# A change to a kernel

A Trainium2 kernel in raw Bass. Each change is traced through the code before it is run; then its result is given, and at the end why.

## The inputs

From the reference program:

~~~python
kernel_name = 'mk_conv_seq_d2_conv_nchw128_r4_8f1e76'
~~~

The reference program's inputs, by name, type and shape:

~~~text
x: float32 [8, 32, 32, 32]
L0_conv_ln1_g: float32 [32]
L0_conv_ln1_b: float32 [32]
L0_conv_scale: float32 [1]
L0_conv_q1: float32 [32, 32, 1, 1]
L0_conv_q3: float32 [32, 32, 3, 3]
L0_conv_k1: float32 [32, 32, 1, 1]
L0_conv_k3: float32 [32, 32, 3, 3]
L0_conv_v1: float32 [32, 32, 1, 1]
L0_conv_v3: float32 [32, 32, 3, 3]
L0_conv_o_w: float32 [32, 32, 1, 1]
L0_conv_ln2_g: float32 [32]
L0_conv_ln2_b: float32 [32]
L0_conv_g1: float32 [64, 32, 1, 1]
L0_conv_g3: float32 [64, 64, 3, 3]
L0_conv_i1: float32 [64, 32, 1, 1]
L0_conv_i3: float32 [64, 64, 3, 3]
L0_conv_r1: float32 [32, 64, 1, 1]
L1_conv_conv1_w: float32 [32, 32, 3, 3]
L1_conv_conv1_b: float32 [32]
L1_conv_conv2_w: float32 [32, 32, 3, 3]
L1_conv_conv2_b: float32 [32]
L1_conv_mask_w: float32 [32, 32, 3, 3]
L1_conv_mask_b: float32 [32]
L1_conv_q_w: float32 [32, 32, 1, 1]
L1_conv_q_b: float32 [32]
L1_conv_k_w: float32 [32, 32, 1, 1]
L1_conv_k_b: float32 [32]
L1_conv_v_w: float32 [32, 32, 1, 1]
L1_conv_v_b: float32 [32]
~~~

## The kernel

This version passes the check below. Parts that the changes do not touch are left out, as marked.

~~~python
from contextlib import ExitStack
import concourse.bass as bass
from concourse import mybir
F32 = mybir.dt.float32
BF16 = mybir.dt.bfloat16
ALU = mybir.AluOpType
ACT = mybir.ActivationFunctionType
AX = mybir.AxisListType
P = 128
B, C, H, W = 8, 32, 32, 32
PAIRS = B // 2
R = P // C
RH = H // R
BLK = RH * W
PW = W + 2
PLANE = (H + 2) * W
D = 4
EC = 64
EPS = 1e-5
SLOPE = 0.2
BANK = 512
TH, TW = 4, 8
KH, KW = TH + 2, TW + 2
KEYS = KH * KW
TA, TB = RH // TH, W // TW
UNITS = 2 * TA * TB
UPB = UNITS // 2
KSLOT = 64
GI_BANKS = (1, 3, 2, 0)
K_EQ, K_HEAD, K_SELJ, K_AVG, K_ID, K_WIN = 0, 32, 160, 164, 292, 420
# ... lines 31 to 37 stand in the diff
    def at(self, pair, k):
        assert k or self.start, self.sem
        return pair * self.per_pair + (k + self.start)
    def before(self, pair):
        return self.at(pair, 0)
    def done(self, pair):
        return self.at(pair, self.per_pair)
def build(nc, x, shape_consts, vectors, w1_qkv, w3_qkv, w1_gi, w3_gi, conv_w, l1_qkv, r1_t, out):
    with ExitStack() as ctx:
        def sb(name, shape, dt=F32):
            return ctx.enter_context(nc.sbuf_tensor(name, shape, dt))
# ... lines 49 to 51 left out
        def signal(name, per_pair, start=0):
            signals.append(Signal(sem(name), per_pair, start))
            return signals[-1]
        ps = ctx.enter_context(nc.psum_tensor("ps", [P, 8, BANK], F32))
        kc = sb("kc", [P, K_END])
        vec = sb("vec", [P, V_END])
# ... lines 58 to 61 left out
        w_conv = sb("w_conv", [P, 3, 3, C])
# ... lines 63 to 68 left out
        win_bf = sb("win_bf", [P, UPB * KEYS], BF16)
        inv_scale = sb("inv_scale", [P, 1])
        half_bm = sb("half_bm", [P, 1])
        ones = sb("ones", [P, 2 * BLK])
        neg_half = sb("neg_half", [P, 2 * RH])
        x_norm = sb("x_norm", [P, 2, BLK])
        x_res = sb("x_res", [P, 2, BLK])
        x1 = sb("x1", [P, 2, BLK])
        x2 = sb("x2", [P, 2, BLK])
# ... lines 78 to 86 stand in the diff
        sh_in = sb("sh_in", [P, 2, PLANE])
        ln_c, ln_d, ln_q = [[sb(f"{t}_{n}", [P, 2 * RH, W]) for n in (1, 2)] for t in ("ln_c", "ln_d", "ln_q")]
        ln_s = [sb(f"ln_s_{n}", [P, 4, 2 * RH]) for n in (1, 2)]
        qk_t = sb("qk_t", [P, 2, BANK])
        v4 = sb("v4", [P, 2, BLK])
        sc_m = sb("sc_m", [P, 2 * D, C])
        sc_d = sb("sc_d", [P, 2 * D])
        sm = sb("sm", [P, 4, 2 * D])
        mix_p = sb("mix_p", [P, 2, D, C])
        mix_s = sb("mix_s", [P, 2, C])
        mix = sb("mix", [P, 2, R, C])
# ... lines 98 to 107 stand in the diff
        xm = sb("xm", [P, 2, RH + 2, PW])
        q_bd = sb("q_bd", [P, UNITS, R, TH * TW])
        k_h = sb("k_h", [P, 2, RH + 2, PW])
        xw = sb("xw", [P, UNITS, KEYS])
        v_t = sb("v_t", [P, UNITS // 2, P])
        prob = sb("prob", [P, UNITS, KSLOT])
        wsm = sb("wsm", [P, 3, UNITS])
        p_t = sb("p_t", [P, UNITS // 2 * R, 2, TH * TW])
        out1 = sb("out1", [P, 2 * BLK])
        res = sb("res", [P, 2 * BLK])
        pv = sb("pv", [P, 2 * BLK])
        dif = sb("dif", [P, 2 * BLK])
# ... lines 120 to 129 left out
        planes_by = {n: {e: signal(f"{n}_planes_{e}", 16 * R // 2 if e == "dma" else 1, start=1)
# ... lines 131 to 137 left out
        g_score = signal("score_steps", 11)
        g_rep = signal("scores_by_head", 1)
        g_pexp = signal("head_exp", 1)
        g_y = signal("attn_out_in_psum", 1, start=1)
        g_x1 = signal("x1_done", 1)
        g_i = signal("gate_info_in_psum", 4, start=1)
        g_gelu = signal("gelu_done", 4)
        g_gi = signal("gated", 4, start=1)
        g_r1 = signal("r1_in_psum", 1, start=1)
# ... lines 147 to 159 stand in the diff
        g_th = signal("tanh_done", 1)
        g_xm = signal("masked_steps", 2, start=1)
        g_halo = signal("halo_copied", 1)
        g_q = signal("q_in_psum", 1)
        g_k = signal("k_in_psum", 1)
        g_v = signal("v_in_psum", 1, start=1)
        g_q_sb = signal("q_in_sbuf", 4)
        g_k_sb = signal("k_in_sbuf", 2)
        g_v_sb = signal("v_in_sbuf", 2)
# ... lines 169 to 185 left out
        def conv1_bank(early):
            return 0 if early else 4
        def average_bank(early):
            return 2 if early else 5
        def mask_bank(early):
            return 3 if early else 6
        def conv2_bank(early):
            return 1 if early else 7
        def flat(t):
            return t.rearrange("p i m -> p (i m)")
        def plane(t):
            return t[:, :, :].rearrange("p i (y x) -> p i y x", x=W)
        def shift_copies(copy, src, planes, s, row_blocks):
            cut_left, cut_right = max(1 - s, 0), max(s - 1, 0)
            n = W - cut_left - cut_right
            for r in row_blocks:
                ins = copy(plane(planes)[C * s:C * s + C, :, 1 + RH * r:1 + RH * r + RH, cut_left:cut_left + n],
                           src[C * r:C * r + C, :, :].rearrange("p i (y x) -> p i y x", x=W)
                           [:, :, :, cut_right:cut_right + n])
            return ins
# ... lines 206 to 208 left out
        def _(sp):
            def load(dst, loaded, pair):
                sp.dma_start(flat(dst[:, :, :]).unsqueeze(1), x_dram[:, bass.ts(pair, 1), :])\
                  .then_inc(loaded.sem, 16)
            load(x_norm, g_xn, 0)
            sp.dma_start(vec[:, :], vectors).then_inc(s_vec, 16)
# ... lines 215 to 217 left out
            sp.dma_start(w_conv[0:3 * C, :, :, :], conv_w).then_inc(s_diag, 16)
            for r in range(R):
# ... lines 220 to 225 left out
            def ln1_planes(pair):
                sp.wait_ge(g_v4.sem, g_v4.before(pair))
                sp.wait_ge(g_ln[0].sem, g_ln[0].done(pair))
                for r in range(R // 2):
                    start = (1 + RH * r) * W
                    sp.dma_start(sh_ln1[C:2 * C, :, start:start + BLK], ln1_out[C * r:C * r + C])\
                      .then_inc(planes_by["ln1"]["dma"].sem, 16)
            def store(pair):
                alone(sp)
                sp.wait_ge(g_fin.sem, g_fin.done(pair))
                sp.dma_start(out_dram[:, bass.ts(pair, 1), :], flat(out_s[:, :, :]).unsqueeze(1))\
# ... lines 237 to 269 left out
        @block.gpsimd
        def _(pool):
            nc.gpsimd.memset(neg_half[:, :], -0.5).then_inc(s_zero, 1)
            nc.gpsimd.memset(ones[:, :], 1.0).then_inc(s_zero, 1)
            def clear(t, done=s_zero):
                nc.gpsimd.memset(t[:], 0.0).then_inc(done, 1)
            def rstd(n, pair):
                g, rs = g_ln[n], g_rs[n]
                pool.wait_ge(g.sem, g.at(pair, 5))
# ... lines 279 to 295 stand in the diff
                pool.wait_ge(g_fin.sem, g_fin.before(pair))
                nc.gpsimd.tensor_tensor(omm[:, :], ones[:, :], msk[:, :], ALU.subtract).then_inc(g.sem, 1)
                pool.wait_ge(g_o1.sem, g_o1.done(pair))
                pool.wait_ge(g_x2.sem, g_x2.done(pair))
                nc.gpsimd.tensor_tensor(res[:, :], out1[:, :], flat(x2[:, :, :]), ALU.add).then_inc(g.sem, 1)
                pool.wait_ge(g.sem, g.at(pair, 1))
                nc.gpsimd.tensor_tensor(dif[:, :], omm[:, :], out1[:, :], ALU.mult).then_inc(g.sem, 1)
                pool.wait_ge(g.sem, g.at(pair, 3))
                nc.gpsimd.tensor_tensor(res[:, :], res[:, :], dif[:, :], ALU.subtract).then_inc(g.sem, 1)
            def final(pair):
                g = g_fin
                pool.wait_ge(g_pv_sb.sem, g_pv_sb.done(pair))
                nc.gpsimd.tensor_tensor(dif[:, :], pv[:, :], omm[:, :], ALU.mult).then_inc(g.sem, 1)
                pool.wait_ge(g.sem, g.at(pair, 1))
                pool.wait_ge(g_out.sem, g_out.before(pair))
                nc.gpsimd.tensor_tensor(flat(out_s[:, :, :]), dif[:, :], res[:, :], ALU.add).then_inc(g.sem, 1)
            def step(pair, norm):
                residual(pair)
                if norm:
# ... lines 315 to 321 stand in the diff
            rstd(0, 0)
            clear(sh_ln2)
            clear(sh_x2)
            clear(sh_in)
            rstd(0, 1)
            clear(xm)
            clear(q_bd, s_late)
            clear(prob, s_late)
            clear(p_t, s_late)
            rstd(1, 0)
            rstd(0, 2)
# ... lines 333 to 346 stand in the diff
        def _(act):
            act.dma_start(w1a[:, :], w1_qkv).then_inc(s_w, 16)
            act.dma_start(w3a[:, :, :, :], w3_qkv).then_inc(s_w, 16)
            act.dma_start(kc[:, :], shape_consts).then_inc(s_consts, 16)
            def squares(n, pair):
                g, sq = g_ln[n], g_sq[n]
                act.wait_ge(g.sem, g.at(pair, 2))
                nc.scalar.activation(ln_q[n][:, :, :], ln_c[n][:, :, :], ACT.Square).then_inc(sq.sem, 1)
            def act_copy(o, i):
                return nc.scalar.activation(o, i, ACT.Copy)
            def planes(name, src, dst, src_ready, reader, pair):
                act.wait_ge(src_ready.sem, src_ready.done(pair))
                act.wait_ge(reader.sem, reader.before(pair))
                shift_copies(act_copy, src, dst, 1, range(R // 2, R) if name == "ln1" else (R - 1,))
                shift_copies(act_copy, src, dst, 2, range(R)).then_inc(planes_by[name]["act"].sem, 1)
            def qk_t_evac(pair, i):
                act.wait_ge(g_qkt.sem, g_qkt.at(pair, i + 1))
                act.wait_ge(g_gram.sem, g_gram.before(pair))
                nc.scalar.activation(qk_t[:, i, :], ps[:, i, :], ACT.Copy).then_inc(g_qkt_sb.sem, 1)
            def v4_evac(pair):
                act.wait_ge(g_v4.sem, g_v4.done(pair))
                act.wait_ge(g_y.sem, g_y.before(pair))
                nc.scalar.activation(v4[:, :, :].rearrange("p i m -> p (i m)"), ps[:, 2, :], ACT.Copy)\
                  .then_inc(g_v4_sb.sem, 1)
            def load_exp_table():
                nc.scalar.activation(table_in[:, :], vec[:, V_SCALE:V_SCALE + 1], ACT.Exp)
            def head_exp(pair):
                act.wait_ge(g_score.sem, g_score.at(pair, 5))
                nc.scalar.activation(sm[:, 2, :], sm[:, 1, :], ACT.Exp).then_inc(g_pexp.sem, 1)
            def gelu(pair, n):
# ... lines 377 to 387 stand in the diff
                act.wait_ge(g_res.sem, g_res.before(pair))
                nc.scalar.activation(th[:, :], ps[:, mask_bank(early), :], ACT.Tanh, bias=half_bm[:, 0:1], scale=0.5)\
                  .then_inc(g_th.sem, 1)
            def out1_evac(pair, early=False):
                act.wait_ge(g_c2.sem, g_c2.done(pair))
                act.wait_ge(g_res.sem, g_res.before(pair))
                nc.scalar.activation(out1[:, :], ps[:, conv2_bank(early), :], ACT.Identity,
                                     bias=vec[:, V_BC2:V_BC2 + 1])\
                  .then_inc(g_o1.sem, 1)
            def q_evac(pair):
                act.wait_ge(g_q.sem, g_q.done(pair))
                act.wait_ge(g_s.sem, g_s.before(pair))
                for r in range(R // 2):
                    rows = slice(C * r, C * r + C)
                    nc.scalar.activation(q_bd[rows, :, r, :],
                                         ps[rows, 4, :].rearrange("p (u m) -> p u m", u=UNITS), ACT.Identity,
                                         bias=vec[rows, V_BQ:V_BQ + 1]).then_inc(g_q_sb.sem, 1)
            def k_evac(pair):
                act.wait_ge(g_k.sem, g_k.done(pair))
                for i in range(2):
                    nc.scalar.activation(k_h[:, i, :, :].rearrange("p y x -> p (y x)"),
                                         ps[:, 5 + i, 0:(RH + 2) * PW], ACT.Identity,
                                         bias=vec[:, V_BK:V_BK + 1]).then_inc(g_k_sb.sem, 1)
            def key_windows(pair):
                act.wait_ge(g_halo.sem, g_halo.done(pair))
                act.wait_ge(g_v.sem, g_v.before(pair))
                for ia in range(2 * TA):
                    i, a = ia // TA, ia % TA
                    for b in range(TB):
                        ins = nc.scalar.activation(
                            xw[:, TB * ia + b, :].rearrange("p (y x) -> p y x", x=KW),
                            xm[:, i, TH * a:TH * a + KH, TW * b:TW * b + KW], ACT.Copy)
                    ins.then_inc(g_xw.sem, 1)
# ... lines 421 to 425 left out
            def probs_t(pair):
                act.wait_ge(g_pv.sem, g_pv.before(pair))
                for t in range(2):
                    act.wait_ge(g_t.sem, g_t.at(pair, t + 1))
                    for h in range(2):
                        rows = slice(KSLOT * h, KSLOT * h + KSLOT)
                        nc.scalar.activation(p_t[rows, 4 * R * t:4 * R * t + 4 * R, h, :],
                                             ps[rows, (7, 4)[t], :].rearrange("p (q m) -> p q m", m=TH * TW),
                                             ACT.Copy).then_inc(g_t_sb.sem, 1)
            def pv_evac(pair):
                act.wait_ge(g_pv.sem, g_pv.done(pair))
                act.wait_ge(g_fin.sem, g_fin.before(pair))
                nc.scalar.activation(pv[:, :], ps[:, 5, :], ACT.Identity, bias=vec[:, V_BV:V_BV + 1])\
                  .then_inc(g_pv_sb.sem, 1)
            def ln1_planes(pair):
                planes("ln1", ln1_out, sh_ln1, g_ln[0], g_v4, pair)
            def ln2_planes(pair):
                planes("ln2", ln2_out, sh_ln2, g_ln[1], g_i, pair)
# ... lines 444 to 456 stand in the diff
                tanh_mask(pair)
                head_exp(pair + 2)
                q_evac(pair)
                k_evac(pair)
                out1_evac(pair)
                key_windows(pair)
                if norm:
                    squares(0, pair + 3)
                window_exp(pair)
# ... lines 466 to 495 left out
            gelu(0, 2)
            gelu(0, 3)
            x2_planes(0)
            ln1_planes(2)
            act.wait_ge(s_wready, W_ALL)
            act.wait_ge(s_late, 5)
            with act.Fori(0, PAIRS - 3) as pair:
                step(pair, True)
            step(PAIRS - 3, False)
# ... lines 505 to 511 stand in the diff
            out1_evac(but_last)
            gelu(last, 0)
            gelu(last, 1)
            q_evac(but_last)
            k_evac(but_last)
            gelu(last, 2)
            gelu(last, 3)
# ... lines 519 to 525 stand in the diff
            pv_evac(but_last)
            q_evac(last)
            k_evac(last)
            key_windows(last)
            window_exp(last)
            out1_evac(last, True)
            probs_t(last)
        @block.vector
        def _(dve):
            for t in (w_bd, w_r1, w_conv, ps[:, 0, 0:12 * C], ps[:, 2, 0:3 * C]):
# ... lines 536 to 545 left out
            def other_constants():
# ... lines 547 to 549 left out
                nc.vector.reciprocal(inv_scale[:, :], vec[:, V_SCALE:V_SCALE + 1]).then_inc(s_wready, 1)
                nc.vector.tensor_scalar(half_bm[:, :], vec[:, V_BM:V_BM + 1], 0.5, None, ALU.mult)\
# ... lines 552 to 559 left out
            def ln_per_row(n, k):
                return ln_s[n][:, k, :].unsqueeze(2).broadcast_to([P, 2 * RH, W])
            def ln_per_col(k):
                return vec[:, V_LN + W * k:V_LN + W * k + W].unsqueeze(1).broadcast_to([P, 2 * RH, W])
            def ln_center(n, src, pair):
                g = g_ln[n]
                x3 = src.rearrange("p i (y x) -> p (i y) x", x=W)
                nc.vector.reduce_sum(ln_s[n][:, 0, :], x3, AX.X).then_inc(g.sem, 1)
                dve.wait_ge(g.sem, g.at(pair, 1))
                nc.vector.scalar_tensor_tensor(out=ln_c[n][:, :, :], in0=ln_per_row(n, 0), scalar=1.0 / W, in1=x3,
                                               op0=ALU.mult, op1=ALU.subtract).then_inc(g.sem, 1)
                dve.wait_ge(g.sem, g.at(pair, 2))
                nc.vector.tensor_tensor(ln_d[n][:, :, :], ln_c[n][:, :, :], ln_per_col(2 * n), ALU.mult)\
                  .then_inc(g.sem, 1)
            def ln_var(n, pair):
# ... lines 575 to 578 left out
                nc.vector.tensor_scalar(ln_s[n][:, 2, :], ln_s[n][:, 1, :], 1.0 / W, EPS, ALU.mult, ALU.add)\
                  .then_inc(g.sem, 1)
            def ln_apply(n, dst, name, pair):
                g, rs = g_ln[n], g_rs[n]
                dve.wait_ge(rs.sem, rs.done(pair))
                nc.vector.tensor_tensor(ln_d[n][:, :, :], ln_d[n][:, :, :], ln_per_row(n, 3), ALU.mult)\
                  .then_inc(g.sem, 1)
                dve.wait_ge(g.sem, g.at(pair, 6))
                planes_read(name, pair)
                nc.vector.tensor_tensor(dst[:, :, :].rearrange("p i (y x) -> p (i y) x", x=W),
                                        ln_per_col(2 * n + 1), ln_d[n][:, :, :], ALU.subtract).then_inc(g.sem, 1)
            def planes_read(name, pair):
                for engine, g in planes_by[name].items():
                    if engine != "dve":
                        dve.wait_ge(g.sem, g.before(pair))
            def planes(name, src, dst, src_ready, reader, pair):
                dve.wait_ge(src_ready.sem, src_ready.done(pair))
                dve.wait_ge(reader.sem, reader.before(pair))
                if name == "ln1":
                    shift_copies(nc.vector.tensor_copy, src, dst, 3, range(R))
                else:
                    shift_copies(nc.vector.tensor_copy, src, dst, 1, range(R - 1))
                shift_copies(nc.vector.tensor_copy, src, dst, 0, range(R)).then_inc(planes_by[name]["dve"].sem, 1)
# ... lines 602 to 604 left out
            def ln1_apply(pair):
                ln_apply(0, ln1_out, "ln1", pair)
                planes("ln1", ln1_out, sh_ln1, g_ln[0], g_v4, pair)
            sm3 = [sm[:, k, :].rearrange("p (i e) -> p i e", e=D) for k in range(3)]
            def per_image(col):
                return sm[:, 3, col:col + 2].unsqueeze(2).broadcast_to([P, 2, D])
            def head_scores(pair):
                g = g_score
                dve.wait_ge(g_gram.sem, g_gram.done(pair))
                eq = kc[:, K_EQ:K_EQ + C].unsqueeze(1).broadcast_to([P, 2 * D, C])
                nc.vector.tensor_tensor(sc_m[:, :, :], ps[:, 3, 0:2 * P].rearrange("p (e c) -> p e c", c=C),
                                        eq, ALU.mult).then_inc(g.sem, 1)
                dve.wait_ge(g.sem, g.at(pair, 1))
                nc.vector.reduce_sum(sc_d[:, :], sc_m[:, :, :], AX.X).then_inc(g.sem, 1)
            def head_max(pair):
                g = g_score
                dve.wait_ge(g_rep.sem, g_rep.done(pair))
                nc.vector.tensor_scalar(sm[:, 0, :], ps[:, 3, 2 * P:2 * P + 2 * D], inv_scale[:, 0:1], None,
                                        ALU.mult).then_inc(g.sem, 1)
# ... lines 624 to 626 left out
                nc.vector.tensor_tensor(sm3[1], sm3[0], per_image(0), ALU.subtract).then_inc(g.sem, 1)
            def head_mix(pair):
# ... lines 629 to 634 left out
                nc.vector.tensor_tensor(sm3[0], sm3[2], per_image(4), ALU.mult).then_inc(g.sem, 1)
                dve.wait_ge(g.sem, g.at(pair, 8))
                for i in range(2):
                    p_b = sm[:, 0, D * i:D * i + D].unsqueeze(2).broadcast_to([P, D, C])
                    ow = vec[:, V_OW:V_OW + D * C].rearrange("p (e o) -> p e o", o=C)
                    mul = nc.vector.tensor_tensor(mix_p[:, i, :, :], ow, p_b, ALU.mult)
# ... lines 641 to 645 left out
                sel = kc[:, K_SELJ:K_SELJ + R].unsqueeze(2).broadcast_to([P, R, C])
                for i in range(2):
                    mul = nc.vector.tensor_tensor(mix[:, i, :, :], sel,
                                                  mix_s[:, i, :].unsqueeze(1).broadcast_to([P, R, C]), ALU.mult)
                mul.then_inc(g.sem, 1)
            def ln2_center(pair):
                dve.wait_ge(g_y.sem, g_y.done(pair))
                dve.wait_ge(g_x.sem, g_x.done(pair))
                nc.vector.tensor_tensor(flat(x1[:, :, :]), ps[:, 3, :], flat(x_res[:, :, :]), ALU.add)\
# ... lines 655 to 657 left out
            def ln2_apply(pair):
                ln_apply(1, ln2_out, "ln2", pair)
                planes("ln2", ln2_out, sh_ln2, g_ln[1], g_i, pair)
            def gated(pair, n):
                dve.wait_ge(g_gelu.sem, g_gelu.at(pair, n + 1))
                dve.wait_ge(g_r1.sem, g_r1.before(pair))
                nc.vector.tensor_tensor(gi[EC * (n % 2):EC * (n % 2) + EC, n // 2, :], ps[EC:P, GI_BANKS[n], :],
                                        gate[EC:P, n, :], ALU.mult).then_inc(g_gi.sem, 1)
            def x2_sum(pair):
                dve.wait_ge(g_r1.sem, g_r1.done(pair))
                dve.wait_ge(g_res.sem, g_res.before(pair))
                planes_read("x2", pair)
                nc.vector.tensor_tensor(flat(x2[:, :, :]), ps[:, 1, :], flat(x1[:, :, :]), ALU.add)\
                  .then_inc(g_x2.sem, 1)
            def inorm(pair, early=False):
                g = g_in
                dve.wait_ge(g_c1.sem, g_c1.done(pair))
                dve.wait_ge(g_avg.sem, g_avg.before(pair))
                for i in range(2):
                    ins = nc.vector.bn_stats(st6[:, i, :], ps[:, conv1_bank(early), BLK * i:BLK * i + BLK])
                ins.then_inc(g.sem, 1)
                dve.wait_ge(g.sem, g.at(pair, 1))
                nc.vector.memset(inorm_v[:, I_WAIT, :], 0.0)
                for i in range(2):
                    ins = nc.vector.bn_aggr(st[:, i, :], st6[:, i, :])
                ins.then_inc(g.sem, 1)
                dve.wait_ge(g.sem, g.at(pair, 2))
                nc.vector.tensor_scalar(inorm_v[:, I_BLOCK_VAR, :], st[:, :, 1], EPS, None, ALU.add)\
                  .then_inc(g.sem, 1)
            def inorm_mean(pair, early=False):
                g = g_in
                dve.wait_ge(g_avg.sem, g_avg.at(pair, 1))
                nc.vector.tensor_tensor(inorm_v[:, I_SHIFT, :], st[:, :, 0], ps[:, average_bank(early), 0:2],
                                        ALU.subtract)\
                  .then_inc(g.sem, 1)
                nc.vector.tensor_scalar(inorm_v[:, I_MEAN, :], ps[:, average_bank(early), 0:2],
                                        vec[:, V_BC1:V_BC1 + 1], None, ALU.add)\
                  .then_inc(g.sem, 1)
                dve.wait_ge(g.sem, g.at(pair, 4))
                for i in range(2):
                    shift = inorm_v[:, I_SHIFT, i:i + 1]
                    ins = nc.vector.scalar_tensor_tensor(
# ... lines 700 to 738 stand in the diff
                                        act_in[:, :, :].rearrange("p i (y x) -> p i y x", x=W), ALU.mult)\
                  .then_inc(g_xm.sem, 1)
                dve.wait_ge(g_xm.sem, g_xm.at(pair, 2))
                for r in range(R - 1):
                    nc.vector.tensor_copy(xm[C * r + C:C * r + 2 * C, :, 0, :], xm[C * r:C * r + C, :, RH, :])
                    ins = nc.vector.tensor_copy(xm[C * r:C * r + C, :, RH + 1, :],
                                                xm[C * r + C:C * r + 2 * C, :, 1, :])
                ins.then_inc(g_halo.sem, 1)
            def q_evac(pair):
                dve.wait_ge(g_q.sem, g_q.done(pair))
                dve.wait_ge(g_s.sem, g_s.before(pair))
                for r in range(R // 2, R):
                    rows = slice(C * r, C * r + C)
                    nc.vector.tensor_scalar(q_bd[rows, :, r, :],
                                            ps[rows, 4, :].rearrange("p (u m) -> p u m", u=UNITS),
                                            vec[rows, V_BQ:V_BQ + 1], None, ALU.add).then_inc(g_q_sb.sem, 1)
            def v_evac(pair):
                dve.wait_ge(g_v.sem, g_v.done(pair))
                dve.wait_ge(g_pv.sem, g_pv.before(pair))
# ... lines 758 to 760 left out
            def window_softmax(pair):
                g = g_sm
                dve.wait_ge(g_t.sem, g_t.before(pair))
                for h in range(2):
# ... lines 765 to 769 left out
                    nc.vector.tensor_tensor(prob[:, units, 0:KEYS], sims, wsm[:, 0, units].unsqueeze(2)
                                            .broadcast_to([P, UPB, KEYS]), ALU.subtract).then_inc(g.sem, 1)
            def window_probs(pair):
                g = g_sm
                for h in range(2):
# ... lines 775 to 780 left out
                    nc.vector.tensor_tensor(prob[:, units, 0:KEYS], prob[:, units, 0:KEYS], wsm[:, 2, units]
                                            .unsqueeze(2).broadcast_to([P, UPB, KEYS]), ALU.mult)\
                      .then_inc(g.sem, 1)
            def final(pair):
                g = g_fin
                dve.wait_ge(g_fin.sem, g_fin.before(pair))
                dve.wait_ge(g_res.sem, g_res.done(pair))
                dve.wait_ge(g_pv.sem, g_pv.done(pair))
                nc.vector.scalar_tensor_tensor(out=dif[:, :], in0=ps[:, 5, :], scalar=vec[:, V_BV:V_BV + 1],
                                               in1=omm[:, :], op0=ALU.add, op1=ALU.mult).then_inc(g.sem, 1)
                dve.wait_ge(g.sem, g.at(pair, 1))
                dve.wait_ge(g_out.sem, g_out.before(pair))
                nc.vector.tensor_tensor(flat(out_s[:, :, :]), dif[:, :], res[:, :], ALU.add).then_inc(g.sem, 1)
            def x2_all(pair):
                x2_sum(pair)
                planes("x2", x2, sh_x2, g_x2, g_c1, pair)
            def step(pair, norm):
                ln2_center(pair + 1)
# ... lines 799 to 811 stand in the diff
                q_evac(pair)
                if norm:
                    ln1_center(pair + 3)
                window_softmax(pair)
                if norm:
                    ln_var(0, pair + 3)
                v_evac(pair)
                window_probs(pair)
                if norm:
# ... lines 821 to 839 left out
            planes("ln1", ln1_out, sh_ln1, g_ln[0], g_v4, 1)
# ... lines 841 to 852 left out
            gated(0, 2)
            gated(0, 3)
            x2_all(0)
            ln1_apply(2)
            with dve.Fori(0, PAIRS - 3) as pair:
                step(pair, True)
            step(PAIRS - 3, False)
            but_last, last = PAIRS - 2, PAIRS - 1
            ln2_center(last)
# ... lines 862 to 873 stand in the diff
            q_evac(but_last)
            gated(last, 2)
            gated(last, 3)
            x2_all(last)
# ... lines 878 to 890 stand in the diff
            window_probs(last)
            v_evac(last)
            final(last)
        @block.tensor
        def _(pe):
            pe.wait_ge(s_w, 64)
            pe.wait_ge(s_zero_bd, 5)
            for d in range(2):
                for m in range(2):
# ... lines 900 to 903 left out
            for s in range(3):
                mm = nc.tensor.matmul(ps[C * s:C * s + C, 2, 0:3 * C], w1a[:, 2 * C:3 * C], w3a[:, s, 2, :],
                                      start=True, stop=True)
            mm.then_inc(s_fold, 1)
            for m in range(2):
                for s in range(3):
                    mm = nc.tensor.matmul(ps[C * s:C * s + C, 1, 3 * EC * m:3 * EC * m + 3 * EC],
                                          w1b[:, C * m:C * m + C], w3b[:, s, m, :], start=True, stop=True)
            mm.then_inc(s_fold, 1)
            def block_conv(planes, bank, weight):
                for dy in range(3):
                    for r in range(R):
                        mm = nc.tensor.matmul(ps[C * r:C * r + C, bank, :], weight(dy),
                                              plane(planes)[:, :, RH * r + dy:RH * r + dy + RH, 0:W],
                                              start=(dy == 0), stop=(dy == 2))
                return mm
            def planes_ready(name, pair):
                for g in planes_by[name].values():
                    pe.wait_ge(g.sem, g.done(pair))
            def qk(pair, i, halves=(0, 1)):
                planes_ready("ln1", pair)
                if i == 1 and not is_first(pair):
                    pe.wait_ge(g_x2.sem, g_x2.before(pair - 1))
                for h in halves:
                    for d in range(0, D, 2):
                        to = ps[:, i, 2 * P * h:2 * P * h + 2 * P]\
                            .rearrange("p (m d c) -> p d m c", m=2, d=D)[:, d:d + 2, :, :]
                        for dy in range(3):
                            at = W * (H // 2 * h + dy) + d
                            mm = nc.tensor.matmul(to, sh_ln1[:, i, at:at + D * P - D + 1:D],
                                                  w_qk[:, dy, :, :, :].rearrange("p d m c -> p (d m c)"),
                                                  start=(dy == 0), stop=(dy == 2), skip_group_check=True)
                if 1 in halves:
                    mm.then_inc(g_qkt.sem, 1)
            def v_by_head(pair):
                xs = plane(sh_ln1)
                for dy in range(3):
                    for d in range(D):
                        mm = nc.tensor.matmul(ps[C * d:C * d + C, 2, :], w_v[:, dy, :],
                                              xs[:, :, dy:dy + H, d:d + W - D + 1:D],
                                              start=(dy == 0), stop=(dy == 2))
                mm.then_inc(g_v4.sem, 1)
            def gram(pair):
                if not is_first(pair):
                    pe.wait_ge(g_x1.sem, g_x1.done(pair - 1))
                for i in range(2):
                    pe.wait_ge(g_qkt_sb.sem, g_qkt_sb.at(pair, i + 1))
                    t = qk_t[:, i, :].rearrange("p (h m k) -> p h m k", h=2, m=2)
                    for h in range(2):
                        mm = nc.tensor.matmul(ps[:, 3, P * i:P * i + P], t[:, h, 1, :], t[:, h, 0, :],
                                              start=(h == 0), stop=(h == 1))
                mm.then_inc(g_gram.sem, 1)
# ... lines 956 to 959 left out
            def attn_out(pair):
                pe.wait_ge(g_score.sem, g_score.done(pair))
                pe.wait_ge(g_v4_sb.sem, g_v4_sb.done(pair))
                for i in range(2):
                    mm = nc.tensor.matmul(ps[:, 3, BLK * i:BLK * i + BLK],
                                          mix[:, i, :, :].rearrange("p j o -> p (j o)"), v4[:, i, :],
                                          start=True, stop=True)
                mm.then_inc(g_y.sem, 1)
# ... lines 968 to 971 left out
            def gate_info(pair, i):
                xs = plane(sh_ln2)
                planes_ready("ln2", pair)
                pe.wait_ge(g_x1.sem, g_x1.done(pair))
                for h in range(2):
                    for dy in range(3):
                        y = H // 2 * h + dy
                        mm = nc.tensor.matmul(ps[:, GI_BANKS[2 * i + h], :],
                                              w_gi[:, dy, :, :].rearrange("p m o -> p (m o)"),
                                              xs[:, i, y:y + H // 2, 0:W], start=(dy == 0), stop=(dy == 2))
                    mm.then_inc(g_i.sem, 1)
            def reduce_1(pair):
                pe.wait_ge(g_gi.sem, g_gi.done(pair))
                for r in range(R):
                    mm = nc.tensor.matmul(ps[C * r:C * r + C, 1, :], w_r1[:, r // 2, :],
                                          gi[:, :, BLK * (r % 2):BLK * (r % 2) + BLK], start=True, stop=True)
                mm.then_inc(g_r1.sem, 1)
            def conv1(pair, early=False):
                planes_ready("x2", pair)
                if not early:
                    pe.wait_ge(g_t_sb.sem, g_t_sb.before(pair))
                block_conv(sh_x2, conv1_bank(early), lambda dy: w_conv[:, 0, dy, :]).then_inc(g_c1.sem, 1)
            def average_mean(pair, early=False):
                avg = kc[:, K_AVG:K_AVG + P]
                pe.wait_ge(g_in.sem, g_in.at(pair, 2))
                if not early:
                    pe.wait_ge(g_pv_sb.sem, g_pv_sb.before(pair))
                nc.tensor.matmul(ps[:, average_bank(early), 0:2], avg, st[:, :, 0], start=True, stop=True).then_inc(g_avg.sem, 1)
            def average_var(pair, early=False):
                avg = kc[:, K_AVG:K_AVG + P]
# ... lines 1002 to 1022 stand in the diff
                    i, a = ia // TA, ia % TA
                    rhs = xm[:, i, 1 + TH * a:1 + TH * a + TH, 1:1 + W]\
                        .rearrange("p y (b x) -> p b y x", x=TW)
                    mm = nc.tensor.matmul(ps[:, 4, P * ia:P * ia + P], w_bd[:, 0, :], rhs, start=True, stop=True)
                mm.then_inc(g_q.sem, 1)
            def window_k(pair):
                pe.wait_ge(g_pv_sb.sem, g_pv_sb.before(pair))
                pe.wait_ge(g_halo.sem, g_halo.done(pair))
                pe.wait_ge(g_in.sem, g_in.done(pair))
                pe.wait_ge(g_th.sem, g_th.done(pair))
                for i in range(2):
                    mm = nc.tensor.matmul(ps[:, 5 + i, 0:(RH + 2) * PW], w_bd[:, 1, :],
                                          xm[:, i, :, :].rearrange("p y x -> p (y x)"), start=True, stop=True)
                mm.then_inc(g_k.sem, 1)
            def window_v(pair, early=False):
                if not early:
# ... lines 1039 to 1041 left out
                for u in range(UNITS):
                    half, t = u % 2, u // 2
                    mm = nc.tensor.matmul(ps[KSLOT * half:KSLOT * half + KEYS, (7, 4)[t // 4],
                                             P * (t % 4):P * (t % 4) + P],
                                          xw[:, u, :], w_bd[:, 2, :], start=True, stop=True)
                mm.then_inc(g_v.sem, 1)
            def window_scores(pair):
                pe.wait_ge(g_q_sb.sem, g_q_sb.done(pair))
                pe.wait_ge(g_k_sb.sem, g_k_sb.done(pair))
                for bank in range(2):
                    nc.tensor.matmul(ps[:, 5 + bank, 0:UPB * KEYS], ident_bf[:, :], win_bf[:, :],
                                     start=True, stop=False, skip_group_check=True)
                    for r in range(0, R, 2):
                        for n in range(UPB):
                            u = UPB * bank + n
                            i, a, b = u // (TA * TB), u // TB % TA, u % TB
                            mm = nc.tensor.matmul(ps[C * r:C * r + 2 * C, 5 + bank, KEYS * n:KEYS * n + KEYS],
# ... lines 1059 to 1061 left out
                    mm.then_inc(g_s.sem, 1)
            def probs_transposed(pair):
                for t in range(UNITS // 2):
# ... lines 1065 to 1067 left out
                    mm = nc.tensor.transpose(ps[:, (7, 4)[t // 4], P * (t % 4):P * (t % 4) + P],
                                             prob[:, 2 * t:2 * t + 2, :].rearrange("p u k -> p (u k)"),
                                             kc[:, K_ID:K_ID + P])
                    if t % 4 == 3:
                        mm.then_inc(g_t.sem, 1)
            def window_out(pair):
                alone(pe)
                pe.wait_ge(g_t_sb.sem, g_t_sb.done(pair))
                for r in range(R):
                    o = ps[C * r:C * r + C, 5, :].rearrange("p (i a y b x) -> p i a b y x", i=2, a=TA, b=TB, x=TW)
                    for t in range(UNITS // 2):
                        i, a, b = t // (TA * TB // 2), t // (TB // 2) % TA, 2 * (t % (TB // 2))
                        mm = nc.tensor.matmul(o[:, i, a, b:b + 2, :, :], v_t[:, t, C * r:C * r + C],
                                              p_t[:, R * t + r, :, :].rearrange("p h m -> p (h m)"),
                                              start=True, stop=True)
                mm.then_inc(g_pv.sem, 1)
# ... lines 1084 to 1123 left out
            pe.wait_ge(s_diag, 16 * (1 + R + 2))
# ... lines 1125 to 1158 left out
def shape_constants():
# ... lines 1160 to 1164 left out
    c[:, K_SELJ:K_SELJ + R] = p[:, None] % D == np.arange(R)
    c[:, K_AVG:K_AVG + P] = (p[:, None] % C == p % C) / R
# ... lines 1167 to 1172 left out
def kernel(**inputs):
# ... lines 1174 to 1179 left out
    def by_partition(v):
        return np.tile(v.reshape(C, 1), (R, 1))
# ... lines 1182 to 1186 left out
    o_rows = np.tile(np.repeat(o_rows.reshape(C // D, D * C), D, axis=0), (R, 1))
    arrays = {
        "x": a["x"].reshape(PAIRS, 2, C, R, BLK).transpose(0, 3, 2, 1, 4).reshape(PAIRS, P, 2 * BLK),
        "shape_consts": shape_constants(),
        "vectors": np.concatenate(
            [by_partition(L1[k]) for k in ("conv1_b", "conv2_b", "mask_b", "q_b", "k_b", "v_b")]
            + [spread_row(L0["scale"])]
# ... lines 1194 to 1210 left out
    args.append(nc.dram_tensor("out_x", (PAIRS, P, 2 * BLK), F32, kind="ExternalOutput").ap())
    build(nc, *args)
    out = run_bass_kernel_spmd(nc, [feed], core_ids=[0]).results[0]["out_x"]
    return out.reshape(PAIRS, R, C, 2, BLK).transpose(0, 3, 2, 1, 4).reshape(B, C, H, W)
~~~

## The check

Each version is built for the chip and then run in the instruction-level simulator with its race detector on. The run must end, and the outputs must be finite and agree with the reference within bounds. A version can fail by a data race, a semaphore race, a deadlock, NaN or inf, wrong values, a read of memory that it has not written, or a refusal by the build. The simulator fills memory that was never written with NaN and refuses most reads of bytes that still belong to an earlier tile. The race detector takes semaphore waits and drains, with what follows from them, as order. Queue order serves between TensorE's matmuls and transposes, except in the row-tile case below; on another engine it does not order a compute instruction's write after an earlier compute instruction's read, whatever the distance. It also counts as data races, when nothing orders them, two engines on one PSUM bank and 32-partition quadrant, reads included; two matmuls from different row tiles of one tiling mode into one bank and quadrant; and two Pool instructions in which different Q7 cores both read or both write the same 16 partitions, the cores being counted from each operand's start partition. A wait on an engine's compute instruction covers its earlier compute instructions. Most reads of SBUF or PSUM bytes last written under another tensor's name are refused, padding included.

## Change 1, to the kernel above

~~~diff
--- before.py
+++ after.py
@@ -31,7 +31,7 @@
 K_END = K_WIN + UPB * KEYS
 V_BC1, V_BC2, V_BM, V_BQ, V_BK, V_BV, V_SCALE, V_LN, V_OW = 0, 1, 2, 3, 4, 5, 6, 7, 7 + 4 * W
 V_END = V_OW + D * C
-I_MEAN, I_SHIFT, I_MOMENT, I_WAIT, I_BLOCK_VAR, I_VAR, I_RSTD = range(7)
+I_MEAN, I_SHIFT, I_MOMENT, I_WAIT, I_BLOCK_VAR, I_VAR, I_RSTD, I_CENTER, I_BIAS = range(9)
 class Signal:
     def __init__(self, sem, per_pair, start):
         self.sem, self.per_pair, self.start = sem, per_pair, start
@@ -78,9 +78,7 @@
         out_s = sb("out_s", [P, 2, BLK])
         ln1_out = sb("ln1_out", [P, 2, BLK])
         ln2_out = sb("ln2_out", [P, 2, BLK])
-        act_c = sb("act_c", [P, 2, BLK])
         act_in = sb("act_in", [P, 2, BLK])
-        w_in = sb("w_in", [P, 2, 2, 3, C])
         sh_ln1 = sb("sh_ln1", [P, 2, PLANE])
         sh_ln2 = sb("sh_ln2", [3 * C, 2, PLANE])
         sh_x2 = sb("sh_x2", [P, 2, PLANE])
@@ -98,10 +96,9 @@
         gate = sb("gate", [P, 4, BANK])
         gi = sb("gi", [P, 2, BANK])
         hn = sb("hn", [P, 2, BLK])
-        hc = sb("hc", [P, 2, BLK])
         st6 = sb("st6", [P, 2, 6])
         st = sb("st", [P, 2, 2])
-        inorm_v = sb("inorm_v", [P, 7, 2])
+        inorm_v = sb("inorm_v", [P, 9, 2])
         th = sb("th", [P, 2 * BLK])
         msk = sb("msk", [P, 2 * BLK])
         omm = sb("omm", [P, 2 * BLK])
@@ -147,13 +144,10 @@
         g_x2 = signal("x2_done", 1, start=1)
         g_xw = signal("key_windows", 2 * TA)
         g_c1 = signal("conv1_in_psum", 1, start=1)
-        g_c1_sb = signal("conv1_in_sbuf", 1)
-        g_in = signal("inorm_steps", 7)
+        g_in = signal("inorm_steps", 8)
         g_avg = signal("inorm_averages", 2, start=1)
-        g_inr = signal("inorm_rstd", 1)
-        g_act = signal("conv1_centered", 1, start=1)
-        g_win = signal("weights_scaled", 2)
-        g_sc = signal("act_scaled", 1)
+        g_inr = signal("inorm_rstd_and_bias", 2)
+        g_act = signal("conv1_normalised", 1)
         g_lr = signal("lrelu_done", 1, start=1)
         g_mk = signal("mask_in_psum", 1)
         g_c2 = signal("conv2_in_psum", 1, start=1)
@@ -279,17 +273,12 @@
                 nc.gpsimd.tensor_tensor(ln_s[n][:, 3, :], ln_s[n][:, 2, :], neg_half[:, :], ALU.pow)\
                   .then_inc(rs.sem, 1)
             def inorm_rstd(pair):
-                pool.wait_ge(g_in.sem, g_in.at(pair, 7))
+                pool.wait_ge(g_in.sem, g_in.at(pair, 8))
                 nc.gpsimd.tensor_tensor(inorm_v[:, I_RSTD, :], inorm_v[:, I_VAR, :], neg_half[:, 0:2], ALU.pow)\
                   .then_inc(g_inr.sem, 1)
-            def scaled_weights(pair):
-                pool.wait_ge(g_inr.sem, g_inr.done(pair))
-                pool.wait_ge(g_c2.sem, g_c2.before(pair))
-                for i in range(2):
-                    by_channel = inorm_v[:, I_RSTD, i:i + 1].broadcast_to([P, 2 * 3 * C])
-                    nc.gpsimd.tensor_tensor(w_in[:, i, :, :, :].rearrange("p k y o -> p (k y o)"),
-                                            w_conv[:, 1:3, :, :].rearrange("p k y o -> p (k y o)"),
-                                            by_channel, ALU.mult).then_inc(g_win.sem, 1)
+                pool.wait_ge(g_inr.sem, g_inr.at(pair, 1))
+                nc.gpsimd.tensor_tensor(inorm_v[:, I_BIAS, :], inorm_v[:, I_CENTER, :], inorm_v[:, I_RSTD, :], ALU.mult)\
+                  .then_inc(g_inr.sem, 1)
             def residual(pair):
                 g = g_res
                 pool.wait_ge(g_xm.sem, g_xm.at(pair, 1))
@@ -315,7 +304,6 @@
                     rstd(0, pair + 3)
                 rstd(1, pair + 2)
                 inorm_rstd(pair + 1)
-                scaled_weights(pair + 1)
                 final(pair)
             clear(sh_ln1)
             pool.wait_ge(s_zero, 1)
@@ -333,14 +321,12 @@
             pool.wait_ge(s_diag, 16 * (1 + R + 2))
             rstd(1, 1)
             inorm_rstd(0)
-            scaled_weights(0)
             with pool.Fori(0, PAIRS - 3) as pair:
                 step(pair, True)
             step(PAIRS - 3, False)
             but_last, last = PAIRS - 2, PAIRS - 1
             residual(but_last)
             inorm_rstd(last)
-            scaled_weights(last)
             final(but_last)
             residual(last)
         @block.scalar
@@ -377,11 +363,13 @@
                 act.wait_ge(g_i.sem, g_i.at(pair, n + 1))
                 act.wait_ge(g_gi.sem, g_gi.before(pair))
                 nc.scalar.activation(gate[EC:P, n, :], ps[0:EC, GI_BANKS[n], :], ACT.Gelu).then_inc(g_gelu.sem, 1)
-            def conv1_evac(pair, early=False):
-                act.wait_ge(g_in.sem, g_in.at(pair, 1))
-                act.wait_ge(g_act.sem, g_act.before(pair))
-                nc.scalar.activation(hc[:, :, :].rearrange("p i m -> p (i m)"), ps[:, conv1_bank(early), :],
-                                     ACT.Identity, bias=vec[:, V_BC1:V_BC1 + 1]).then_inc(g_c1_sb.sem, 1)
+            def inorm_apply(pair, early=False):
+                act.wait_ge(g_inr.sem, g_inr.done(pair))
+                act.wait_ge(g_lr.sem, g_lr.before(pair))
+                for i in range(2):
+                    ins = nc.scalar.activation(hn[:, i, :], ps[:, conv1_bank(early), BLK * i:BLK * i + BLK], ACT.Identity,
+                                               bias=inorm_v[:, I_BIAS, i:i + 1], scale=inorm_v[:, I_RSTD, i:i + 1])
+                ins.then_inc(g_act.sem, 1)
             def tanh_mask(pair, early=False):
                 act.wait_ge(g_mk.sem, g_mk.done(pair))
                 act.wait_ge(g_xm.sem, g_xm.before(pair))
@@ -444,13 +432,13 @@
             def x2_planes(pair):
                 planes("x2", x2, sh_x2, g_x2, g_c1, pair)
             def in_planes(pair):
-                planes("in", act_c, sh_in, g_lr, g_c2, pair)
+                planes("in", act_in, sh_in, g_lr, g_c2, pair)
             def step(pair, norm):
                 load_exp_table()
                 squares(1, pair + 1)
-                conv1_evac(pair)
                 qk_t_evac(pair + 2, 0)
                 qk_t_evac(pair + 2, 1)
+                inorm_apply(pair)
                 in_planes(pair)
                 v4_evac(pair + 2)
                 ln2_planes(pair + 1)
@@ -505,7 +493,7 @@
             but_last, last = PAIRS - 2, PAIRS - 1
             load_exp_table()
             squares(1, last)
-            conv1_evac(but_last)
+            inorm_apply(but_last)
             in_planes(but_last)
             ln2_planes(last)
             tanh_mask(but_last)
@@ -519,7 +507,7 @@
             key_windows(but_last)
             x2_planes(last)
             window_exp(but_last)
-            conv1_evac(last, True)
+            inorm_apply(last, True)
             in_planes(last)
             tanh_mask(last, True)
             probs_t(but_last)
@@ -700,39 +688,27 @@
                         out=inorm_v[:, I_MOMENT, i:i + 1], in0=shift, scalar=shift,
                         in1=inorm_v[:, I_BLOCK_VAR, i:i + 1], op0=ALU.mult, op1=ALU.add)
                 ins.then_inc(g.sem, 1)
-            def center(pair):
-                dve.wait_ge(g_c1_sb.sem, g_c1_sb.done(pair))
-                dve.wait_ge(g_in.sem, g_in.at(pair, 5))
-                dve.wait_ge(g_lr.sem, g_lr.before(pair))
-                for i in range(2):
-                    ins = nc.vector.tensor_scalar(hn[:, i, :], hc[:, i, :], inorm_v[:, I_MEAN, i:i + 1], None,
-                                                  ALU.subtract)
-                ins.then_inc(g_act.sem, 1)
+                dve.wait_ge(g.sem, g.at(pair, 5))
+                nc.vector.tensor_scalar(inorm_v[:, I_CENTER, :], inorm_v[:, I_MEAN, :], vec[:, V_BC1:V_BC1 + 1], -1.0,
+                                        ALU.subtract, ALU.mult).then_inc(g.sem, 1)
             def variance(pair, early=False):
                 dve.wait_ge(g_avg.sem, g_avg.at(pair, 2))
                 nc.vector.tensor_copy(inorm_v[:, I_VAR, :], ps[:, average_bank(early), 2:4]).then_inc(g_in.sem, 1)
             def lrelu(pair):
                 dve.wait_ge(g_c2.sem, g_c2.before(pair))
                 dve.wait_ge(g_act.sem, g_act.done(pair))
+                dve.wait_ge(g_xm.sem, g_xm.before(pair))
                 planes_read("in", pair)
-                nc.vector.scalar_tensor_tensor(out=flat(act_c[:, :, :]), in0=flat(hn[:, :, :]), scalar=SLOPE,
+                nc.vector.scalar_tensor_tensor(out=flat(act_in[:, :, :]), in0=flat(hn[:, :, :]), scalar=SLOPE,
                                                in1=flat(hn[:, :, :]), op0=ALU.mult, op1=ALU.max)\
                   .then_inc(g_lr.sem, 1)
             def in_planes(pair):
-                planes("in", act_c, sh_in, g_lr, g_c2, pair)
-            def scaled_act(pair):
-                dve.wait_ge(g_inr.sem, g_inr.done(pair))
-                dve.wait_ge(g_lr.sem, g_lr.done(pair))
-                dve.wait_ge(g_xm.sem, g_xm.before(pair))
-                for i in range(2):
-                    ins = nc.vector.tensor_scalar(act_in[:, i, :], act_c[:, i, :], inorm_v[:, I_RSTD, i:i + 1], None,
-                                                  ALU.mult)
-                ins.then_inc(g_sc.sem, 1)
+                planes("in", act_in, sh_in, g_lr, g_c2, pair)
             def masked(pair):
                 dve.wait_ge(g_th.sem, g_th.done(pair))
                 nc.vector.tensor_scalar(msk[:, :], th[:, :], 0.5, 0.5, ALU.mult, ALU.add).then_inc(g_xm.sem, 1)
                 dve.wait_ge(g_xm.sem, g_xm.at(pair, 1))
-                dve.wait_ge(g_sc.sem, g_sc.done(pair))
+                dve.wait_ge(g_lr.sem, g_lr.done(pair))
                 dve.wait_ge(g_v.sem, g_v.before(pair))
                 nc.vector.tensor_tensor(xm[:, :, 1:1 + RH, 1:1 + W],
                                         msk[:, :].rearrange("p (i y x) -> p i y x", i=2, x=W),
@@ -799,13 +775,11 @@
                 ln_var(1, pair + 1)
                 inorm(pair)
                 inorm_mean(pair)
-                center(pair)
                 variance(pair)
                 lrelu(pair)
                 in_planes(pair)
                 head_scores(pair + 2)
                 ln2_apply(pair + 1)
-                scaled_act(pair)
                 head_max(pair + 2)
                 masked(pair)
                 head_mix(pair + 2)
@@ -862,12 +836,10 @@
             ln_var(1, last)
             inorm(but_last)
             inorm_mean(but_last)
-            center(but_last)
             variance(but_last)
             lrelu(but_last)
             in_planes(but_last)
             ln2_apply(last)
-            scaled_act(but_last)
             masked(but_last)
             gated(last, 0)
             gated(last, 1)
@@ -878,13 +850,11 @@
             window_softmax(but_last)
             inorm(last, True)
             inorm_mean(last, True)
-            center(last)
             variance(last, True)
             lrelu(last)
             in_planes(last)
             v_evac(but_last)
             window_probs(but_last)
-            scaled_act(last)
             masked(last)
             q_evac(last)
             window_softmax(last)
@@ -1002,21 +972,11 @@
                 pe.wait_ge(g_in.sem, g_in.at(pair, 6))
                 nc.tensor.matmul(ps[:, average_bank(early), 2:4], avg, inorm_v[:, I_MOMENT, :], start=True, stop=True)\
                   .then_inc(g_avg.sem, 1)
-            def refine_conv(k, bank):
-                for i in range(2):
-                    for dy in range(3):
-                        for r in range(R):
-                            mm = nc.tensor.matmul(ps[C * r:C * r + C, bank, BLK * i:BLK * i + BLK],
-                                                  w_in[:, i, k, dy, :],
-                                                  plane(sh_in)[:, i, RH * r + dy:RH * r + dy + RH, 0:W],
-                                                  start=(dy == 0), stop=(dy == 2))
-                return mm
             def mask_conv(pair, early=False):
                 planes_ready("in", pair)
-                pe.wait_ge(g_win.sem, g_win.done(pair))
-                refine_conv(1, mask_bank(early)).then_inc(g_mk.sem, 1)
+                block_conv(sh_in, mask_bank(early), lambda dy: w_conv[:, 2, dy, :]).then_inc(g_mk.sem, 1)
             def conv2(pair, early=False):
-                refine_conv(0, conv2_bank(early)).then_inc(g_c2.sem, 1)
+                block_conv(sh_in, conv2_bank(early), lambda dy: w_conv[:, 1, dy, :]).then_inc(g_c2.sem, 1)
             def window_q(pair):
                 pe.wait_ge(g_xm.sem, g_xm.done(pair))
                 for ia in range(2 * TA):
~~~

### Trace

1. Hunks in order.
 - `I_CENTER, I_BIAS` are added, and `inorm_v` grows from 7 to 9 rows.
 - `act_c`, `w_in` and `hc` go.
 - Signals: `g_in` goes from 7 to 8 per pair and `g_inr` from 1 to 2. `g_act` loses `start=1`. `g_c1_sb`, `g_win` and `g_sc` go.
 - Pool: `inorm_rstd` waits for step 8 and also writes `I_BIAS`; `scaled_weights` goes in three places.
 - ACT: `conv1_evac` becomes `inorm_apply`, reading bank 4 (0 when early) into `hn`. In `step` it moves behind the two `qk_t_evac` calls.
 - `in_planes` on ACT and DVE reads `act_in`.
 - DVE: `center` and `scaled_act` go, a centring instruction joins `inorm_mean`, `lrelu` writes `act_in`, and `masked` waits on `g_lr`.
 - PE: `refine_conv` becomes `block_conv` with `w_conv` indices 2 and 1.

2. Step counts of `g_in`. For pair 0, bn_stats gives 1, bn_aggr 2, block variance 3, shift 4, mean 5, moment 6, centre 7 and `variance` 8. The centring waits for 5, so `I_MEAN` has landed. `average_var` waits for 6, still the moment. Pool waits `g_in.at(pair, 8)`: 8, 16, and 32 for pair 3. All increments come from DVE in queue order, so no different increment can meet a wait. `window_k` waits `g_in.done(pair)`, now 8, which still covers the last read of bank 5 by `variance`. The counts agree.

3. Arithmetic. `I_MEAN` is average plus bc1. The centring gives (I_MEAN − bc1)·(−1) = −average. `I_BIAS` is −average·rstd, so `hn` = conv·rstd − average·rstd. The conv bias cancels under the normalisation, and bn_stats also saw the bank without bias. Formerly the leaky ReLU of the centred value was scaled by rstd, in the weights for the convs and in `act_in` for `masked`. Since rstd is positive, lrelu(rstd·x) = rstd·lrelu(x). Same values up to rounding.

4. Operand legality. The Trainium skill's ScalarE page says the bias and scale may be `[128,1]` per-partition pointers, so `bias=inorm_v[:, I_BIAS, i:i + 1], scale=inorm_v[:, I_RSTD, i:i + 1]` fits. The input is 256 fp32 columns of one bank, the output fp32 in SBUF. The centring takes one pointer scalar and one immediate; the builder call already takes each kind. Pool touches only SBUF, all 128 partitions from start 0 in both products, so each core stays on its own partitions. `I_RSTD` is read after `g_inr.at(pair, 1)`.

5. Does the PE read correct weights? The old `w_in` index 0 was `w_conv[:, 1]` (conv2) and index 1 was `w_conv[:, 2]` (mask). The new lambdas use 1 and 2 respectively. DVE's initial loop lists `w_conv`, the DMA fills rows 0 to 95, and `conv1` reads the same tensor after `pe.wait_ge(s_diag, ...)`. `block_conv` writes 2·8·32 = 512 columns, one bank, four quadrants. The `start` of row block r clears only its own quadrant, so the interleaved dy loop keeps each group whole.

6. Removed wait: `mask_conv` no longer waits for `g_win`. Could it overwrite bank 6 while the previous pair's scores are still read? `planes_ready("in", pair)` waits on the DVE and ACT planes. DVE's planes come after `window_probs(pair-1)`, and ACT's after `window_exp(pair-1)` and the rest of the previous step. A wait on an engine's compute instruction covers its earlier compute instructions, so those reads are done. Bank 7 for `conv2` is covered likewise. In the last pair, banks 3 and 1 are read earlier on DVE, by `ln2_center(last)`, `gated` and `x2_all(last)`. Closed.

7. Bank 4 is now held until `inorm_apply`. ACT waits on `g_inr.done`, which follows both DVE bn_stats reads, so ACT and DVE do not meet in the bank. The next writer is `window_q`, waiting `g_xm.done(pair)`; that comes from `masked`, which waits `g_lr.done`, and `lrelu` waits `g_act.done`. For the last pair bank 0 has no later writer among the printed lines. Closed by that chain.

8. Overwriting `hn`: ACT waits `g_lr.before(pair)`, so the previous `lrelu` has finished reading. With `start=1` the first wait is for 1, the initial credit `g_lr` already had. `g_act` has only `done` waits left: 1 for pair 0, 2 for pair 1. Its lost start therefore matches.

9. Overwriting `act_in` in `lrelu(pair)`. Readers of the previous pair are ACT's planes, DVE's planes and DVE's `masked`. DVE queue order does not order a write after a read in this check. `planes_read("in", pair)` covers ACT. `g_c2.before(pair)` means conv2(pair−1), behind a `mask_conv` that waited on DVE's planes. The new `g_xm.before(pair)` covers `masked`. All three are closed. `masked` itself reads after `g_lr.done(pair)`.

10. Reuse of `inorm_v` rows. Pool rewrites `I_RSTD` and `I_BIAS` for pair+1 after DVE's `variance(pair+1)`. DVE reached that after `lrelu(pair)`, which waited for ACT's `g_act`. So ACT's reads are ordered. DVE's next `I_CENTER` and `I_VAR` writes follow the same wait, which follows Pool's reads through `g_inr`. `I_MEAN` is rewritten after waits for later `g_in` values, past centring's 7.

11. Can a new cycle arise? DVE `lrelu(pair)` needs ACT `inorm_apply(pair)`, now behind `qk_t_evac(pair + 2, 1)`. That needs PE's `qk(pair+2)`, whose ln1 planes and `g_x2.before(pair + 1)` were made in the previous DVE step. The PE order is left out; but the old ACT `in_planes(pair)` stood behind the same evacuations, so qk cannot follow `mask_conv` there. Could qk follow something that needs DVE past `lrelu`, yet not ACT's planes? Of the printed PE functions, `window_q` onwards need later DVE work of this pair, which needs the tanh of `mask_conv`; `gate_info(pair+1)`, with `reduce_1(pair+1)` behind it, needs later DVE work too; and `gram` needs these evacuations itself. `gate_info(pair+1)` needs ACT's `ln2_planes`, behind `in_planes` too.

12. Pool side: `inorm_rstd(pair)` lies in Pool step pair−1 behind `residual(pair-1)` and `rstd(1, pair+1)`. These need `squares(1, pair+1)` and `ln_var(1, pair+1)`, both before the new waits on ACT and DVE. `final(pair-1)` stands after it. In the tail `inorm_rstd(last)` follows only `residual(but_last)`, whose `out1_evac(but_last)` precedes `inorm_apply(last, True)` on ACT. That call keeps the old evacuation's place, behind `window_exp(but_last)`, fed by `window_softmax(but_last)` ahead of `lrelu(last)`. No cycle found.

13. Weighing: no fault was found. The riskiest new access is `lrelu` overwriting `act_in`, which now has three readers; the added `dve.wait_ge(g_xm.sem, g_xm.before(pair))`, with `g_c2.before` and `planes_read`, closes it. The remaining doubt is the unprinted PE order. The forecast is a pass.

Verdict before the run: it passes the check (chance of passing: 86 in 100).

### Result

The version passed the check. It also gave the right result on a Trainium2 chip.

## Why change 1 passed

A near version failed with a data race:

~~~text
RaceCondition: Single-core race (core 0)
READ(inorm_v) without proper synchronization with prior op WRITE(inorm_v) which is DVE instruction #127, but this READ is only synchronized with DVE instructions through #126.
Prior Instruction I-934 : DVE TensorScalarPtr out=[dt.float32@inorm_v_set:[[18, 128], [1, 2]]] in=[dt.float32@ps_set+2560:[[4096, 128], [1, 2]], dt.float32@vec_set:[[263, 128], [1, 1]]] op0=AluOpType.add reverse0=False op1=AluOpType.bypass reverse1=False apply_transpose=False is_tensor_scalar_addr=False is_scalar_tensor_tensor=False is_tensor_tensor_scan=False negate_second_output=False  update:S[inorm_steps]++1
[cut]
~~~

From that version to this one (the hunks that bear on the fault; 10 others are left out):

~~~diff
--- before.py
+++ after.py
@@ -689,4 +689,5 @@
                         in1=inorm_v[:, I_BLOCK_VAR, i:i + 1], op0=ALU.mult, op1=ALU.add)
                 ins.then_inc(g.sem, 1)
+                dve.wait_ge(g.sem, g.at(pair, 5))
                 nc.vector.tensor_scalar(inorm_v[:, I_CENTER, :], inorm_v[:, I_MEAN, :], vec[:, V_BC1:V_BC1 + 1], -1.0,
                                         ALU.subtract, ALU.mult).then_inc(g.sem, 1)
~~~

The weak spot is the new centring instruction in `inorm_mean`. It reads `I_MEAN`, written by DVE earlier in the same function, with the moment pair between. The moment waits only for `g.at(pair, 4)`, which is the shift; the mean is increment 5. The added `dve.wait_ge(g.sem, g.at(pair, 5))` covers it.

The near version lacked that line. Its message names the prior write: a `TensorScalarPtr` add of two columns at PSUM offset 2560, that is 5 × 512, bank 5, with a `vec` scalar, updating `inorm_steps`. Of the printed lines that fits the `I_MEAN` write. The reader is cut off; the centring is the only printed instruction that reads `I_MEAN`, and the added wait stands directly before it. "Only synchronized … through #126" matches a wait that ends at the shift.

The deciding rule is the check's: waits and drains count as order. The Trainium skill's VectorE page agrees that queue order does not make a same-engine read-after-write safe. It also says one intervening DVE op removed the measured staleness, so the near version's effect on a chip is open: no chip run of it is shown.

The ten other differing hunks are not printed, and the message names only `inorm_v`. In the version that passed, `act_in` is kept safe by `g_xm.before(pair)`, `g_c2.before(pair)` and `planes_read`.

The trace in hindsight. The forecast was right. Step 2 decided it: "The centring waits for 5, so `I_MEAN` has landed"; the recount gives shift 4, mean 5, moment 6, centre 7, variance 8. Step 13 ranked the `act_in` overwrite as riskiest; the near run shows that the `I_MEAN` read needed its own line too.

One slip, in step 1: "`scaled_weights` goes in three places". The diff removes its definition and three calls, four places; nothing rests on it.

Steps 6, 7, 9 and 11 lean on PE order that is left out, and step 5 on the unprinted clearing of `w_conv`. The pass settles for the simulator that no cycle or bank conflict arose there, and the chip run that its result was right.

To carry over. When a DVE instruction is added that reads an earlier DVE result, count the semaphore steps and check that a wait, direct or through another engine, covers the writer by its own increment or a later DVE compute instruction's, or that an explicit drain stands between, since a wait for the step before it alone leaves the read unordered in this check.
